# A change to a kernel

A Trainium2 kernel in raw Bass. Each change is traced through the code before it is run; then its result is given, and at the end why.

## The inputs

From the reference program:

~~~python
kernel_name = 'mk_gnn_ffn_d4_gnn_r8_32a928'
~~~

The reference program's inputs, by name, type and shape:

~~~text
x: float32 [256, 768]
src: int32 [4096]
dst: int32 [4096]
edge_type_3: int32 [4096]
L0_gnn_query_embs: float32 [8, 64, 768]
L0_gnn_W_rel1: float32 [3, 768, 768]
L0_gnn_W_root1: float32 [768, 768]
L0_gnn_b1: float32 [768]
L0_gnn_W_rel2: float32 [3, 768, 768]
L0_gnn_W_root2: float32 [768, 768]
L0_gnn_b2: float32 [768]
L0_gnn_Wg: float32 [768, 1536]
L0_gnn_bg: float32 [768]
L0_gnn_Wq: float32 [768, 1536]
L0_gnn_bq: float32 [768]
L0_ffn_g1: float32 [768]
L0_ffn_b1: float32 [768]
L0_ffn_g2: float32 [768]
L0_ffn_b2: float32 [768]
L0_ffn_Wr: float32 [768]
L0_ffn_br: float32 []
L0_ffn_Wq: float32 [768, 768]
L0_ffn_bq: float32 [768]
L0_ffn_Wk: float32 [768, 768]
L0_ffn_bk: float32 [768]
L0_ffn_Wv: float32 [768, 768]
L0_ffn_bv: float32 [768]
L0_ffn_Wo: float32 [768, 768]
L0_ffn_bo: float32 [768]
L0_ffn_Wm: float32 [768, 768]
L0_ffn_bm: float32 [768]
L0_ffn_W1: float32 [768, 384]
L0_ffn_bf1: float32 [384]
L0_ffn_W2: float32 [384, 768]
L0_ffn_bf2: float32 [768]
L1_gnn_W1: float32 [768, 1024]
L1_gnn_a_src1: float32 [4, 256]
L1_gnn_a_dst1: float32 [4, 256]
L1_gnn_b1: float32 [1024]
L1_gnn_g1: float32 [1024]
L1_gnn_be1: float32 [1024]
L1_gnn_Wr1: float32 [768, 1024]
L1_gnn_br1: float32 [1024]
L1_gnn_W2: float32 [1024, 768]
L1_gnn_a_src2: float32 [1, 768]
L1_gnn_a_dst2: float32 [1, 768]
L1_gnn_b2: float32 [768]
L1_gnn_g2: float32 [768]
L1_gnn_be2: float32 [768]
L1_gnn_Wr2: float32 [1024, 768]
L1_gnn_br2: float32 [768]
L1_ffn_Wr: float32 [8, 768]
L1_ffn_Wi: float32 [8, 384, 768]
L1_ffn_bi: float32 [8, 384]
L1_ffn_Wo: float32 [8, 768, 384]
L1_ffn_bo: float32 [8, 768]
L2_gnn_W1: float32 [1024, 768]
L2_gnn_att_src1: float32 [8, 128]
L2_gnn_att_dst1: float32 [8, 128]
L2_gnn_b1: float32 [1024]
L2_gnn_W2: float32 [768, 1024]
L2_gnn_att_src2: float32 [1, 768]
L2_gnn_att_dst2: float32 [1, 768]
L2_gnn_b2: float32 [768]
L2_ffn_gate_w: float32 [8, 768]
L2_ffn_gate_b: float32 [8]
L2_ffn_W1: float32 [8, 768, 768]
L2_ffn_B1: float32 [8, 768]
L2_ffn_W3: float32 [8, 768, 768]
L2_ffn_B3: float32 [8, 768]
L2_ffn_W2: float32 [8, 384, 768]
L2_ffn_B2: float32 [8, 768]
L2_ffn_Ws1: float32 [768, 768]
L2_ffn_Bs1: float32 [768]
L2_ffn_Ws3: float32 [768, 768]
L2_ffn_Bs3: float32 [768]
L2_ffn_Ws2: float32 [384, 768]
L2_ffn_Bs2: float32 [768]
L3_gnn_W: float32 [64, 64]
L3_gnn_attn_l: float32 [1, 12, 64]
L3_gnn_attn_r: float32 [1, 12, 64]
L3_gnn_W_res: float32 [64, 64]
L3_ffn_W_qkv: float32 [2304, 768]
L3_ffn_b_qkv: float32 [2304]
L3_ffn_W_gate: float32 [8, 768]
L3_ffn_b_gate: float32 [8]
L3_ffn_A: float32 [8, 16, 768]
L3_ffn_B_lora: float32 [8, 2304, 16]
L3_ffn_W_proj: float32 [768, 768]
L3_ffn_b_proj: float32 [768]
~~~

## The kernel

This version passes the check below. Parts that the changes do not touch are left out, as marked.

~~~python
from contextlib import ExitStack
import concourse.bass as bass
from concourse import mybir
P = 128
F32 = mybir.dt.float32
BF16 = mybir.dt.bfloat16
I32 = mybir.dt.int32
I16 = mybir.dt.int16
ALU = mybir.AluOpType
ACT = mybir.ActivationFunctionType
AX = mybir.AxisListType
N = 256
D = 768
KT = 6
NSLOT = 4
SLOT = 4608
NROW = 3
BIG = -1.0e30
NEDGE_T = 32
COLS = {}
MARKS = []
def _cols():
    at = 0
    for name, n in [
        ("g0b1", 6), ("g0b2", 6), ("g0bg", 6), ("g0bq", 6),
        ("f0g1", 6), ("f0b1", 6), ("f0g2", 6), ("f0b2", 6), ("f0Wr", 6), ("f0bq", 6), ("f0bk", 6),
        ("f0bf1", 3), ("f0br", 1),
        ("g1g1", 8), ("g1be1", 8), ("g1br1", 8),
        ("f1bi", 24), ("f1Wr", 48),
        ("f2gw", 48), ("f2gb", 8), ("f2B1", 48), ("f2B3", 48), ("f2Bs1", 6), ("f2Bs3", 6),
        ("g3BD", 256), ("f3bq", 6), ("f3bk", 6), ("f3gw", 48), ("f3gb", 8),
        ("ident", 128), ("iota", 768), ("pidx", 2), ("lt8", 64), ("eps", 1),
    ]:
        COLS[name] = (at, n)
        at += n
    return at
NCOL = _cols()
class Queue:
    def __init__(self, sem):
        self.sem, self.count, self.items = sem, 0, []
    def do(self, fn, *after):
        self.count += 1
        self.items.append((after, fn, self.sem, 1))
        return (self.sem, self.count)
    def quiet(self, fn, *after):
        self.items.append((after, fn, None, 0))
    def dma(self, fn, sem, *after):
        self.items.append((after, fn, sem, 16))
    def emit(self, eng):
        seen = {}
        for after, fn, sem, inc in self.items:
            for s, v in after:
                if seen.get(id(s), 0) < v:
                    eng.wait_ge(s, v)
                    seen[id(s)] = v
            ins = fn(eng)
            if sem is not None:
                ins.then_inc(sem, inc)
class Bank:
    def __init__(self, t):
        self.t, self.free = t, ()
class Slot:
    def __init__(self, ap, sem):
        self.ap, self.sem, self.loads, self.free = ap, sem, 0, ()
def build(nc, dr, out, dbg=None):
    ctx = ExitStack()
    with ctx:
        def sb(name, n, dt=F32):
            return ctx.enter_context(nc.sbuf_tensor(name, [P, n], dt))
        def newsem(name):
            return ctx.enter_context(nc.semaphore(name))
        banks = [Bank(ctx.enter_context(nc.psum_tensor(f"ps{i}", [P, 512], F32))) for i in range(8)]
        ring = [Slot(sb(f"w{i}", SLOT), newsem(f"s_w{i}")) for i in range(NSLOT)]
        rows = [Slot(sb(f"r{i}", 1024), newsem(f"s_r{i}")) for i in range(NROW)]
        X = sb("X", 1536)
        XN = sb("XN", 1536)
        XTt = sb("XT", 1536)
        cp = sb("cp", NCOL)
        Cn = sb("Cn", 512)
        NM = sb("NM", 512)
        C1 = sb("C1", 512)
        NM1 = sb("NM1", 512)
        AhTt = sb("AhT", 1536)
        SM = sb("SM", 3072)
        WK = sb("WK", 18432)
        s_v, s_s, s_g, s_t = newsem("s_v"), newsem("s_s"), newsem("s_g"), newsem("s_t")
        s_x, s_c, s_e, s_q, s_out, s_dbg = (newsem(n) for n in ("s_x", "s_c", "s_e", "s_q", "s_out", "s_dbg"))
        V, S, G, T, L = Queue(s_v), Queue(s_s), Queue(s_g), Queue(s_t), Queue(None)
        L2 = S
        x3 = X[:, :].rearrange("p (m f) -> p m f", m=2)
        xn3 = XN[:, :].rearrange("p (m f) -> p m f", m=2)
        XT = XTt[:, :].rearrange("p (k n) -> p k n", k=KT)
        AhT = AhTt[:, :].rearrange("p (r k n) -> p r k n", r=3, k=2)
        Cn3, NM3, C13, NM13 = (t[:, :].rearrange("p (m s) -> p m s", m=2) for t in (Cn, NM, C1, NM1))
        def col(name, i=0, n=None):
            a, w = COLS[name]
            return cp[:, a + i:a + i + (w - i if n is None else n)]
        ident = col("ident")
        sm_at = [0]
        def small(n):
            a = sm_at[0]
            sm_at[0] += n
            assert sm_at[0] <= 3072
            return SM[:, a:a + n]
        def wk(_at, **kw):
            n = 1
            for v in kw.values():
                n *= v
            names = list(kw)
            v = WK[:, _at:_at + n]
            if len(names) == 1:
                return v
            return v.rearrange("p (%s) -> p %s" % (" ".join(names), " ".join(names)),
                               **{k: kw[k] for k in names[:-1]})
        turn = [0, 0]
        def load(name, width, index=None):
            s = ring[turn[0] % NSLOT]
            turn[0] += 1
            src = dr[name] if index is None else dr[name][index]
            L.dma(lambda e, s=s, src=src: e.dma_start(s.ap[:, 0:width], src), s.sem, *s.free)
            s.loads += 1
            s.tok = (s.sem, 16 * s.loads)
            return s
        def wv(s, a, kt, n):
            return s.ap[:, a:a + kt * n].rearrange("p (k n) -> p k n", k=kt)
        def load_row(name, width, parts=None):
            s = rows[turn[1] % NROW]
            turn[1] += 1
            if parts is None:
                L.dma(lambda e, s=s: e.dma_start(s.ap[:, 0:width], dr[name].partition_broadcast(P)), s.sem, *s.free)
            else:
                L.dma(lambda e, s=s: e.dma_start(s.ap[0:parts, 0:width], dr[name]), s.sem, *s.free)
            s.loads += 1
            s.tok = (s.sem, 16 * s.loads)
            return s
        bt = [0]
        def bank():
            b = banks[bt[0] % 8]
            bt[0] += 1
            return b
        def mm(b, o, pairs, after, first=True, last=True):
            n = len(pairs)
            tok = None
            for i, pr_ in enumerate(pairs):
                l, r = pr_[0], pr_[1]
                a = tuple(after) + tuple(b.free) if i == 0 else ()
                a += tuple(pr_[2:])
                fn = lambda e, l=l, r=r, st=(i == 0 and first), sp=(i == n - 1 and last): e.matmul(
                    o, l, r, start=st, stop=sp, skip_group_check=not (first and last))
                if i == n - 1:
                    tok = T.do(fn, *a)
                else:
                    T.quiet(fn, *a)
            return tok
        def tr(b, o, i, after):
            n = i.shape[0]
            return T.do(lambda e: e.transpose(o, i, ident[0:n, 0:n]), *after, *b.free)
        ev = [0]
        def copy(o, i, *after):
            ev[0] += 1
            if ev[0] % 2:
                return S.do(lambda e: e.activation(o, i, ACT.Copy), *after)
            return V.do(lambda e: e.tensor_copy(o, i), *after)
        def act(o, i, f, *after, bias=0.0, scale=1.0, accum=None):
            kw = dict(bias=bias, scale=scale)
            if accum is not None:
                kw["accum_out"] = accum
            return S.do(lambda e: e.activation(o, i, f, **kw), *after)
        def tt(o, a, b, op, *after, q=None):
            return (q or V).do(lambda e: e.tensor_tensor(o, a, b, op), *after)
        def ts(o, a, s1, s2, op0, op1, *after, q=None):
            if op1 is None:
                return (q or V).do(lambda e: e.tensor_scalar(o, a, s1, None, op0), *after)
            return (q or V).do(lambda e: e.tensor_scalar(o, a, s1, s2, op0, op1), *after)
        def stt(o, a, s, b, op0, op1, *after):
            return V.do(lambda e: e.scalar_tensor_tensor(out=o, in0=a, scalar=s, in1=b, op0=op0, op1=op1), *after)
        def red(o, a, op, *after, negate=None):
            if negate:
                return V.do(lambda e: e.tensor_reduce(o, a, AX.X, op, negate=True), *after)
            return V.do(lambda e: e.tensor_reduce(o, a, AX.X, op), *after)
        def ln(src, dst, F, after, dst_free=()):
            half = F // 2
            ag = small(4).rearrange("p (m a) -> p m a", m=2)
            rs = small(2)
            sts = [small(12), small(12)]
            for m in range(2):
                for c in range(2):
                    t = V.do(lambda e, m=m, c=c: e.bn_stats(
                        sts[m][:, 6 * c:6 * c + 6], src[:, m, c * half:(c + 1) * half]), *per_tile(after, m))
                t = V.do(lambda e, m=m: e.bn_aggr(ag[:, m, :], sts[m]), t)
            t = act(rs, ag[:, :, 1], ACT.Sqrt, t, bias=col("eps"))
            t = V.do(lambda e: e.reciprocal(rs, rs), t)
            return [V.do(lambda e, m=m: e.tensor_scalar(
                dst[:, m, 0:F], src[:, m, 0:F], ag[:, m, 0:1], rs[:, m:m + 1], ALU.subtract, ALU.mult), t, *dst_free)
                for m in range(2)]
        def per_tile(after, m):
            return after[m] if isinstance(after, tuple) else after
        def to_T(src, kt, dst, after, evac=None, dst_free=()):
            bs = [bank() for _ in range(kt // 2)]
            for m in range(2):
                for k in range(kt):
                    b, h = bs[k // 2], (k % 2) * 256
                    t = tr(b, b.t[:, h + m * P:h + (m + 1) * P], src[:, m, k * P:(k + 1) * P], per_tile(after, m))
                    if m and k % 2:
                        b.tok = t
            toks = []
            for k in range(0, kt, 2):
                b = bs[k // 2]
                if evac is not None:
                    r = [evac(k + h, b.t[:, h * 256:h * 256 + 256], b.tok) for h in range(2)]
                    b.free = tuple(r)
                    toks += r
                else:
                    t = copy(dst[:, k:k + 2, :], b.t[:, :].rearrange("p (k n) -> p k n", k=2), b.tok, *dst_free)
                    b.free = (t,)
                    toks += [t, t]
            return toks
        def lin_node(lhs, after, w, wtok, n, evac, extra=None):
            toks, t = [], None
            for m in range(2):
                for c0 in range(0, n, 512):
                    c1 = min(n, c0 + 512)
                    b = bank()
                    o = b.t[:, 0:c1 - c0]
                    pairs = [(l[:, m * P:(m + 1) * P], r[:, c0:c1]) for l, r in zip(lhs, w)]
                    if extra is not None:
                        pairs.append(extra(m, c0, c1))
                    t = mm(b, o, pairs, tuple(after) + tuple(wtok))
                    r = evac(m, c0, c1, o, t)
                    b.free = (r,)
                    toks.append(r)
            return toks, t
        def lin_T(w, f, rhs, after, n=256):
            b = bank()
            o = b.t[:, 0:n]
            t = mm(b, o, [(l[:, f * P:(f + 1) * P], r) for l, r in zip(w, rhs)], after)
            return b, o, t
        def pair(lt, *more):
            return ([lt[0], *more], [lt[1], *more])
        def tiles(v, k):
            return [v[:, i, :] for i in range(k)]
# ... lines 242 to 247 left out
        qT = wk(0, k=6, n=512)
        L.dma(lambda e: e.dma_start(wk(0, n=3072), dr["queries"]), s_q)
        lt = ln(x3, xn3, D, [(s_x, 16), ctok])
# ... lines 251 to 255 left out
        NB = 4
# ... lines 257 to 279 left out
        for j in range(6):
# ... lines 281 to 283 left out
            crt.append(a)
        qgT = wk(3072, k=6, n=512)
        w = load("Wgq", SLOT)
        wt = tiles(wv(w, 0, 6, 768), 6)
        qgt = []
        for f in range(6):
            b, o, t = lin_T(wt, f, tiles(qT, 6), [w.tok, (s_q, 16)], n=512)
            t2 = act(qgT[:, f, :], o, ACT.Identity, t, ctok, bias=col("g0bg", f, 1))
            b.free = (t2,)
            qgt.append(t2)
        w.free = (t,)
        a = red(cnt, wk(13056, j=6, n=256), ALU.add, *crt)
        a = tt(Cn3, Cr[:, 0, :, :], Cr[:, 1, :, :], ALU.add, *crt)
        ctot = tt(Cn3, Cn3, Cr[:, 2, :, :], ALU.add, a)
        a = ts(cnt, cnt, 1.0, None, ALU.max, None, ctot)
        a = V.do(lambda e: e.reciprocal(cnt, cnt), a)
        Cj = wk(13056, j=6, n=256)
        a = tt(Cj, Cj, cnt.unsqueeze(2).broadcast_to((P, 6, 256)), ALU.mult, a)
        aht = []
        for r in range(3):
            b = bank()
            for k in range(2):
                for m in range(2):
                    t = tr(b, b.t[:, k * 256 + m * P:k * 256 + (m + 1) * P], Cr[:, r, m, k * P:(k + 1) * P], (a,))
            t = copy(AhT[:, r, :, :], b.t[:, :].rearrange("p (k n) -> p k n", k=2), t)
            b.free = (t,)
            aht.append(t)
        nmt = ts(NM[:, :], Cn[:, :], 0.0, BIG, ALU.is_equal, ALU.mult, ctot)
        t = V.do(lambda e: e.tensor_copy(C1[:, :], Cn[:, :]), ctot)
        for m in range(2):
            t = tt(C13[:, m, m * P:(m + 1) * P], C13[:, m, m * P:(m + 1) * P], ident, ALU.add, t, ctok)
        c1t = ts(NM1[:, :], C1[:, :], 0.0, BIG, ALU.is_equal, ALU.mult, t)
        MARKS.append(("L0gnn", len(T.items)))
        hT = wk(6144, k=6, n=256)
        hgT = wk(7680, k=6, n=256)
        qiT = wk(9216, k=6, n=256)
        aT = wk(10752, k=6, n=256)
        ahT = wk(12288, r=3, k=6, n=256)
        TB = [wk(12288 + 2048 * i, n=32, l=64) for i in range(3)]
        def rgcn(hN, hNt, hTin, hTt, rel, root, bcol, out_free):
            at = {}
            for r in range(3):
                for f in range(6):
                    if f % 2 == 0:
                        b = bank()
                    h = (f % 2) * 256
                    t = mm(b, b.t[:, h:h + 256],
                           [(hN[:, k, f * P:(f + 1) * P], AhT[:, r, k, :]) for k in range(2)], [*hNt, *aht])
                    if f % 2:
                        t = copy(ahT[:, r, f - 1:f + 1, :], b.t[:, :].rearrange("p (k n) -> p k n", k=2), t,
                                 *out_free)
                        b.free = (t,)
                        at[r, f] = at[r, f - 1] = t
            bs = [bank() for _ in range(3)]
            for i in range(4):
                w = load(root, SLOT) if i == 0 else load(rel, SLOT, i - 1)
                W = wv(w, 0, 6, 768)
                for f in range(6):
                    b, h = bs[f // 2], (f % 2) * 256
                    for k in range(6):
                        rhs = hTin[:, k, :] if i == 0 else ahT[:, i - 1, k, :]
                        aft = []
                        if k == 0:
                            aft = [w.tok] + (list(b.free) + list(hTt) if i == 0 else [])
                        if i > 0 and f == 0:
                            aft.append(at[i - 1, k])
                        fn = lambda e, b=b, h=h, W=W, k=k, f=f, rhs=rhs, st=(i == 0 and k == 0 and f % 2 == 0), \
                            sp=(i == 3 and k == 5): e.matmul(
                            b.t[:, h:h + 256], W[:, k, f * P:(f + 1) * P], rhs, start=st, stop=sp,
                            skip_group_check=True)
                        if k == 5:
                            t = T.do(fn, *aft)
                        else:
                            T.quiet(fn, *aft)
                    if i == 3:
                        if f % 2 == 0:
                            prev = t
                w.free = (t,)
            toks = []
            for f in range(6):
                b, h = bs[f // 2], (f % 2) * 256
                r = act(hT[:, f, :], b.t[:, h:h + 256], ACT.Relu, t, bias=col(bcol, f, 1))
                toks.append(r)
                b.free = (r,)
            return toks, t
        tbf = [()] * 3
        tbi = [0]
        def gate(ht):
            w = load("Wgh", SLOT)
            wt = tiles(wv(w, 0, 6, 768), 6)
            hgt = []
            for f in range(6):
                b, o, t = lin_T(wt, f, tiles(hT, 6), [w.tok, *ht])
                r = act(hgT[:, f, :], o, ACT.Copy, t)
                b.free = (r,)
                hgt.append(r)
            w.free = (t,)
            qit = []
            for f in range(6):
                for bb in range(8):
                    i = tbi[0] % 3
                    tbi[0] += 1
                    B = TB[i]
                    hv = hgT[:, f, bb * 32:(bb + 1) * 32].unsqueeze(2).broadcast_to((P, 32, 64))
                    qv = qgT[:, f, bb * 64:(bb + 1) * 64].unsqueeze(1).broadcast_to((P, 32, 64))
                    q2 = qT[:, f, bb * 64:(bb + 1) * 64].unsqueeze(1).broadcast_to((P, 32, 64))
                    t = tt(B, hv, qv, ALU.add, hgt[f], qgt[f], *tbf[i], q=G)
                    t = act(B, B, ACT.Sigmoid, t)
                    t = tt(B, B, q2, ALU.mult, t)
                    t = red(qiT[:, f, bb * 32:(bb + 1) * 32], B, ALU.add, t)
                    tbf[i] = (t,)
                qit.append(t)
            wa = load("Wqh", SLOT)
            wb = load("Wqq", SLOT)
            wt = tiles(wv(wa, 0, 6, 768), 6) + tiles(wv(wb, 0, 6, 768), 6)
            at = []
            for f in range(6):
                b, o, t = lin_T(wt, f, tiles(hT, 6) + tiles(qiT, 6), [wa.tok, wb.tok, *ht, *qit])
                r = act(aT[:, f, :], o, ACT.Sigmoid, t, bias=col("g0bq", f, 1))
                b.free = (r,)
                at.append(r)
            wa.free = wb.free = (t,)
            r = act(qiT, qiT, ACT.Tanh, t)
            r = tt(qiT, qiT, hT, ALU.subtract, r, t)
            r = tt(qiT, qiT, aT, ALU.mult, r, *at)
            r = tt(hT, hT, qiT, ALU.add, r, t)
            return r
        ht, _ = rgcn(xn3, lt, XT, xtt, "Wrel1", "Wroot1", "g0b1", [])
        r = gate(ht)
        hnt = []
        for m in range(2):
            for c in range(2):
                b = bank()
                for k in range(3):
                    f = c * 3 + k
                    t = tr(b, b.t[:, k * P:(k + 1) * P], hT[:, f, m * P:(m + 1) * P], (r,))
                t = copy(xn3[:, m, c * 384:(c + 1) * 384], b.t[:, 0:384], t)
                b.free = (t,)
                hnt.append(t)
        last_red = [x for y in tbf for x in y]
        ht, _ = rgcn(xn3, hnt, hT, [r], "Wrel2", "Wroot2", "g0b2", last_red)
        r = gate(ht)
        xt = []
        for m in range(2):
            for c in range(2):
                b = bank()
                for k in range(3):
                    f = c * 3 + k
                    t = tr(b, b.t[:, k * P:(k + 1) * P], hT[:, f, m * P:(m + 1) * P], (r,))
                xv = x3[:, m, c * 384:(c + 1) * 384]
                t = tt(xv, xv, b.t[:, 0:384], ALU.add, t)
                b.free = (t,)
                xt.append(t)
        ndbg = [0]
        dbg_after = []
        def snapshot(toks):
            if dbg is None:
                return []
            i = ndbg[0]
            ndbg[0] += 1
            L.dma(lambda e: e.dma_start(dbg[i].rearrange("(m p) f -> p m f", p=P), x3), s_dbg, *toks)
            return [(s_dbg, 16 * ndbg[0])]
        xt = list(xt) + snapshot(xt)
        def attention(qTv, kTv, vv, after, E0, ctx_out):
            Eb = [wk(E0 + 512 * i, m=2, n=256) for i in range(3)]
# ... lines 449 to 452 left out
            def scores(h):
                p, k = (h % 2) * 64, h // 2
                b = bank()
                for m in range(2):
                    t = mm(b, b.t[:, m * 256:(m + 1) * 256],
                           [(qTv[p:p + 64, k, m * P:(m + 1) * P], kTv[p:p + 64, k, :])], after)
                mx, sm = small(2), small(2)
# ... lines 460 to 462 left out
                E = Eb[h % 3]
# ... lines 464 to 471 left out
            def turn_p(h):
                b = bank()
                E = Eb[h % 3]
                for k in range(2):
                    for m in range(2):
                        t = tr(b, b.t[:, k * 256 + m * P:k * 256 + (m + 1) * P], E[:, m, k * P:(k + 1) * P],
                               (st[h],))
                efree[h % 3] = (t,)
                t = copy(Pb[h % 3], b.t[:, :].rearrange("p (k n) -> p k n", k=2), t, *pfree[h % 3])
                b.free = (t,)
                st[h] = t
# ... lines 483 to 504 left out
        lt = ln(x3, xn3, D, xt)
        HN = wk(0, m=2, f=768)
# ... lines 507 to 514 left out
        b.free = (srt,)
# ... lines 516 to 520 left out
        b.free = (t,)
# ... lines 522 to 542 left out
        b.free = (mrt,)
# ... lines 544 to 548 left out
        b.free = (mtt,)
# ... lines 550 to 566 left out
        for name, dst, bc in (("f0Wq", qA, "f0bq"), ("f0Wk", kA, "f0bk")):
# ... lines 568 to 576 left out
        rb = load_row("f0bv", 768)
        vt, t = lin_node(tiles(nT, 6), nt, tiles(wv(w, 0, 6, 768), 6), [w.tok], 768,
                         lambda m, c0, c1, p, t: tt(vA[:, m, c0:c1], p, rb.ap[:, c0:c1], ALU.add, t, rb.tok))
        w.free, rb.free = (t,), tuple(vt)
# ... lines 581 to 583 left out
        rb = load_row("f0bom", 768, parts=2)
# ... lines 585 to 589 left out
        wo.free = wm.free = rb.free = (t,)
        lt = ln(hx, xn3, D, ot)
# ... lines 592 to 603 left out
        rb = load_row("f0bf2", 768)
        t = tt(x3, x3, hx, ALU.add, *ot)
        t = tt(x3, x3, rb.ap[:, 0:768].unsqueeze(1).broadcast_to((P, 2, 768)), ALU.add, t, rb.tok)
        rb.free = (t,)
        xt, t = lin_node(tiles(gT, 3), gt, w2, [], 768, lambda m, c0, c1, p, tk, t=t: tt(
            x3[:, m, c0:c1], x3[:, m, c0:c1], p, ALU.add, tk, t))
        w.free = (t,)
        xt = list(xt) + snapshot(xt)
        def ttr(o, a, b, op0, op1, init, acc, *after):
            return V.do(lambda e: e.tensor_tensor_reduce(o, a, b, 1.0, init, op0, op1, acc), *after)
        def head_dots(xl, H, C, row_s, row_d, after, tmp):
            res = []
            t = None
# ... lines 617 to 633 left out
        def gat(H, C, xl, xlt, row_s, row_d, Cm, NMm, cmt, E0, o_evac, free=(), during=None):
            tmp = WK[:, E0:E0 + 3072]
            (asr, ast), (ads, adt) = head_dots(xl, H, C, row_s, row_d, [*xlt, *free], tmp)
            E = wk(E0, m=2, h=H, n=256)
            PT = [wk(E0 + 2 * H * 256 + 512 * i, k=2, n=256) for i in range(3)]
            F = [wk(E0 + 2 * H * 256 + 1536 + 512 * i, m=2, n=256) for i in range(3)]
# ... lines 640 to 664 left out
            def soft(h):
                Fh = F[h % 3]
                for m in range(2):
                    act(Fh[:, m, :], E[:, m, h, :], ACT.Exp, t1, t2, r, *ffree[h % 3], bias=b1[:, m, h:h + 1])
                    a = act(E[:, m, h, :], E[:, m, h, :], ACT.Exp, bias=b2[:, m, h:h + 1], scale=0.2)
                a = tt(E[:, :, h, :], E[:, :, h, :], Fh, ALU.max, a)
                ffree[h % 3] = (a,)
                for m in range(2):
                    et[h] = ttr(E[:, m, h, :], E[:, m, h, :], Cm[:, m, :], ALU.mult, ALU.add, 0.0,
                                den[:, m, h:h + 1], a)
            def turn_p(h):
                b = bank()
                for k in range(2):
                    for m in range(2):
                        t = tr(b, b.t[:, k * 256 + m * P:k * 256 + (m + 1) * P], E[:, m, h, k * P:(k + 1) * P],
                               (et[h],))
                t = copy(PT[h % 3], b.t[:, :].rearrange("p (k n) -> p k n", k=2), t, *pfree[h % 3])
                b.free = (t,)
                pt[h] = t
# ... lines 684 to 711 left out
            return toks, t
        def scale_evac(dst, C):
            def f(m, h0, h1, c0, c1, p, den, toks):
                if c1 - c0 < C:
                    return V.do(lambda e: e.tensor_scalar(dst[:, m, c0:c1], p, den[:, h0:h0 + 1], None, ALU.mult),
                                *toks)
                n = h1 - h0
                return tt(dst[:, m, h0 * C:h1 * C].rearrange("p (h c) -> p h c", h=n),
                          p.rearrange("p (h c) -> p h c", h=n),
                          den[:, h0:h1].unsqueeze(2).broadcast_to((P, n, C)), ALU.mult, *toks)
            return f
        def bcast2(row, n):
            return row.ap[:, 0:n].unsqueeze(1).broadcast_to((P, 2, n))
        MARKS.append(("L1gnn", len(T.items)))
        lt = ln(x3, xn3, D, xt)
        xtt = to_T(xn3, KT, XT, pair(lt))
        xl = wk(0, m=2, f=1024)
# ... lines 729 to 737 left out
        def skip1():
            for c in range(2):
                w = load("g1Wr1", 3072, c)
                wt = tiles(wv(w, 0, 6, 512), 6)
                for f in range(4):
                    b, o, t = lin_T(wt, f, tiles(XT, 6), [w.tok, *xtt])
                    r = act(rT[:, c * 4 + f, :], o, ACT.Identity, t, bias=col("g1br1", c * 4 + f, 1))
                    b.free = (r,)
                    rt.append(r)
                w.free = (t,)
# ... lines 748 to 751 left out
        rb = load_row("g1b1", 1024)
        t = tt(o1, o1, bcast2(rb, 1024), ALU.add, *ot, rb.tok)
        rb.free = (t,)
        lt = ln(o1, o1, 1024, [t])
# ... lines 756 to 759 left out
        xl = wk(2048, m=2, f=768)
# ... lines 761 to 767 left out
        def skip2():
            ws = [load("g1Wr2", 3072, c) for c in range(2)]
            wt = [x for w in ws for x in tiles(wv(w, 0, 4, 768), 4)]
            rb = load_row("g1br2", 768)
            r2t, t = lin_node(tiles(h1T, 8), [h1t], wt, [w.tok for w in ws], 768,
                              lambda m, c0, c1, p, t: tt(x3[:, m, c0:c1], x3[:, m, c0:c1], p, ALU.add, t, *lt))
            for w in ws:
                w.free = (t,)
            r2t = tt(x3, x3, bcast2(rb, 768), ALU.add, *r2t, rb.tok)
            rb.free = (r2t,)
            r2.append(r2t)
# ... lines 779 to 782 left out
        rb = load_row("g1b2", 768)
        t = tt(o1, o1, bcast2(rb, 768), ALU.add, *ot, rb.tok)
        rb.free = (t,)
        lt = ln(o1, o1, 768, [t])
        rb = load_row("g1g2", 768)
        t = tt(o1, o1, bcast2(rb, 768), ALU.mult, *lt, rb.tok)
        rb.free = (t,)
        rb = load_row("g1be2", 768)
        t = tt(o1, o1, bcast2(rb, 768), ALU.add, t, rb.tok)
        rb.free = (t,)
        t = tt(x3, x3, o1, ALU.add, t, *r2)
        xt = [t] + snapshot([t])
# ... lines 795 to 808 left out
        def gate_logits(wname, xT, xtt):
            b = bank()
            wvw = col(wname).rearrange("p (k e) -> p k e", k=6)
            for m in range(2):
                t = mm(b, b.t[:, 8 * m:8 * m + 8],
                       [(xT[:, k, m * P:(m + 1) * P], wvw[:, k, :]) for k in range(6)], xtt)
            return b, b.t[:, 0:16].rearrange("p (m e) -> p m e", m=2), t
        def softmax8(z, t):
            mx, sm = small(2), small(2)
            t = red(mx, z, ALU.max, t)
            t = tt(z, z, mx.unsqueeze(2).broadcast_to((P, 2, 8)), ALU.subtract, t)
            t = act(z, z, ACT.Exp, t)
            return sm, t
        def norm8(z, w, sm, t):
            t = red(sm, w, ALU.add, t)
            t = V.do(lambda e: e.reciprocal(sm, sm), t)
            return tt(z, z, sm.unsqueeze(2).broadcast_to((P, 2, 8)), ALU.mult, t)
        def comb_T(comb, n, t, at):
            b = bank()
            for m in range(2):
                t2 = mm(b, b.t[0:n, m * P:(m + 1) * P], [(comb[:, m, :], ident)], [t])
            o = wk(at, n=256)
            r = V.do(lambda e: e.tensor_copy(o[0:n, :], b.t[0:n, 0:256]), t2)
            b.free = (r,)
            return o, r
        MARKS.append(("L1ffn", len(T.items)))
        lt = ln(x3, xn3, D, xt)
        xtt = to_T(xn3, KT, XT, pair(lt))
        b, z, t = gate_logits("f1Wr", XT, xtt)
        lg = small(16).rearrange("p (m e) -> p m e", m=2)
        t = V.do(lambda e, z=z: e.tensor_copy(lg, z), t)
        b.free = (t,)
        sel, t = top2(lg, 8, t)
        sm, t = softmax8(lg, t)
        t = tt(lg, lg, sel, ALU.mult, t)
        cbt = norm8(lg, lg, sm, t)
        comb = lg
        cT, cTt = comb_T(comb, 8, cbt, 0)
        rb = load_row("f1bo", 768, parts=8)
        xt = [None] * 4
        for m in range(2):
            for ci, (c0, c1) in enumerate(((0, 512), (512, 768))):
                b = bank()
                t = mm(b, b.t[:, 0:c1 - c0], [(cT[0:8, m * P:(m + 1) * P], rb.ap[0:8, c0:c1])], [cTt, rb.tok])
                xt[2 * m + ci] = tt(x3[:, m, c0:c1], x3[:, m, c0:c1], b.t[:, 0:c1 - c0], ALU.add, t, *lt)
                b.free = (xt[2 * m + ci],)
        rb.free = (t,)
        gbuf = [wk(256 + 768 * i, k=3, n=256) for i in range(2)]
        gfree = [(), ()]
        pend = []
        def down(w, w2, gv, gt, comb, e, gi):
            idx = [0]
            def evac(m, c0, c1, p, t):
                i = idx[0]
                idx[0] += 1
                xv = x3[:, m, c0:c1]
                xt[i] = stt(xv, p, comb[:, m, e:e + 1], xv, ALU.mult, ALU.add, t, xt[i], cbt) if comb is not None \
                    else tt(xv, xv, p, ALU.add, t, xt[i])
                return xt[i]
            _, t = lin_node(tiles(gv, 3), gt, w2, [w.tok], 768, evac)
            gfree[gi] = (t,)
            w.free = (t,)
        for e in range(8):
            w = load("f1W", SLOT, e)
            w1 = tiles(wv(w, 0, 6, 384), 6)
            w2 = tiles(wv(w, 2304, 3, 768), 3)
            gv = gbuf[e % 2]
            gt = []
            for f in range(3):
                b, o, t = lin_T(w1, f, tiles(XT, 6), [w.tok, *xtt])
                r = act(gv[:, f, :], o, ACT.Gelu, t, *gfree[e % 2], bias=col("f1bi", e * 3 + f, 1))
                b.free = (r,)
                gt.append(r)
            if pend:
                down(*pend.pop())
            pend.append((w, w2, gv, gt, comb, e, e % 2))
        down(*pend.pop())
        xt = list(xt) + snapshot(xt)
        MARKS.append(("L2gnn", len(T.items)))
        lt = ln(x3, xn3, D, xt)
        xtt = to_T(xn3, KT, XT, pair(lt))
        xl = wk(0, m=2, f=1024)
        xlt = []
        for c in range(2):
            w = load("g2W1", 3072, c)
            a, t = lin_node(tiles(XT, 6), xtt, tiles(wv(w, 0, 6, 512), 6), [w.tok], 512,
                            lambda m, c0, c1, p, t, c=c: copy(xl[:, m, c * 512:(c + 1) * 512], p, t, *xt[:4]))
            w.free = (t,)
            xlt += a
        rs, rd = load_row("g2as1", 1024), load_row("g2ad1", 1024)
        o1 = wk(2048, m=2, f=1024)
        ot, t = gat(8, 128, xl, xlt, rs, rd, Cn3, NM3, [nmt], 6144, scale_evac(o1, 128))
        rb = load_row("g2b1", 1024)
        t = tt(o1, o1, bcast2(rb, 1024), ALU.add, *ot, rb.tok)
        rb.free = (t,)
        h1T = wk(4096, k=8, n=256)
        nt = to_T(o1, 8, h1T, [t], evac=lambda k, p, t: act(h1T[:, k, :], p, ACT.Relu, t))
        xl = wk(0, m=2, f=768)
        ws = [load("g2W2", 3072, c) for c in range(2)]
        wt = [x for w in ws for x in tiles(wv(w, 0, 4, 768), 4)]
        xlt, t = lin_node(tiles(h1T, 8), nt, wt, [w.tok for w in ws], 768,
                          lambda m, c0, c1, p, t: copy(xl[:, m, c0:c1], p, t, *ot))
        for w in ws:
            w.free = (t,)
        rs, rd = load_row("g2as2", 768), load_row("g2ad2", 768)
        o1 = wk(2048, m=2, f=768)
        ot, t = gat(1, 768, xl, xlt, rs, rd, Cn3, NM3, [nmt], 6144, scale_evac(o1, 768))
        rb = load_row("g2b2", 768)
        t = tt(o1, o1, bcast2(rb, 768), ALU.add, *ot, rb.tok)
        rb.free = (t,)
        t = tt(x3, x3, o1, ALU.add, t)
        xt = [t] + snapshot([t])
        MARKS.append(("L2ffn", len(T.items)))
        lt = ln(x3, xn3, D, xt)
        xtt = to_T(xn3, KT, XT, pair(lt))
        b, z, t = gate_logits("f2gw", XT, xtt)
        sc = small(16).rearrange("p (m e) -> p m e", m=2)
        t = V.do(lambda e, z=z: e.tensor_copy(sc, z), t)
        b.free = (t,)
        sm, t = softmax8(sc, t)
        t = norm8(sc, sc, sm, t)
        sg = small(16).rearrange("p (m e) -> p m e", m=2)
        t = tt(sg, sc, col("f2gb").unsqueeze(1).broadcast_to((P, 2, 8)), ALU.add, t)
        gs = small(8).rearrange("p (m g) -> p m g", m=2)
        t = red(gs, sg.rearrange("p m (g a) -> p m g a", a=2), ALU.add, t)
        keep, t = top2(gs, 4, t)
        t = ts(keep, keep, 1.0, -BIG, ALU.subtract, ALU.mult, t)
        for m in range(2):
            t = tt(sg[:, m, :].rearrange("p (g a) -> p g a", a=2), sg[:, m, :].rearrange("p (g a) -> p g a", a=2),
                   keep[:, m, :].unsqueeze(2).broadcast_to((P, 4, 2)), ALU.add, t)
        sel, t = top2(sg, 8, t)
        comb9 = small(18).rearrange("p (m e) -> p m e", m=2)
        t = V.do(lambda e: e.memset(comb9[:, :, 8:9], 1.0), t)
        cbt = tt(comb9[:, :, 0:8], sc, sel, ALU.mult, t)
        cT, cTt = comb_T(comb9, 9, cbt, 0)
        rb = load_row("f2B2", 768, parts=9)
        xt = [None] * 4
        for m in range(2):
            for ci, (c0, c1) in enumerate(((0, 512), (512, 768))):
                b = bank()
                t = mm(b, b.t[:, 0:c1 - c0], [(cT[0:9, m * P:(m + 1) * P], rb.ap[0:9, c0:c1])], [cTt, rb.tok])
                xt[2 * m + ci] = tt(x3[:, m, c0:c1], x3[:, m, c0:c1], b.t[:, 0:c1 - c0], ALU.add, t, *lt)
                b.free = (xt[2 * m + ci],)
        rb.free = (t,)
        hb = [wk(256 + 3072 * i, k=6, n=256) for i in range(2)]
        sb2 = [wk(256 + 3072 * i + 1536, k=3, n=256) for i in range(2)]
        gb2 = [wk(256 + 3072 * i + 2304, k=3, n=256) for i in range(2)]
        gfree[:] = [(), ()]
        hfree = [(), ()]
        pend = []
        for e in range(9):
            i = e % 2
            n1, n3 = ("f2Ws1", "f2Ws3") if e == 8 else ("f2W1", "f2W3")
            wa = load(n1, SLOT, None if e == 8 else e)
            wb = load(n3, SLOT, None if e == 8 else e)
            wta, wtb = tiles(wv(wa, 0, 6, 768), 6), tiles(wv(wb, 0, 6, 768), 6)
            b1 = (lambda f: col("f2Bs1", f, 1)) if e == 8 else (lambda f, e=e: col("f2B1", e * 6 + f, 1))
            b3 = (lambda f: col("f2Bs3", f, 1)) if e == 8 else (lambda f, e=e: col("f2B3", e * 6 + f, 1))
            H = hb[i]
            r1 = []
            for f in range(6):
                b, o, t = lin_T(wta, f, tiles(XT, 6), [wa.tok, *xtt])
                r = act(H[:, f, :], o, ACT.Identity, t, *hfree[i], bias=b1(f))
                b.free = (r,)
                r1.append(r)
# ... lines 974 to 977 left out
            for f in range(6):
                b, o, t = lin_T(wtb, f, tiles(XT, 6), [wb.tok])
                r = stt(H[:, f, :], o, b3(f), H[:, f, :], ALU.add, ALU.mult, t, r1[f])
                b.free = (r,)
                r3.append(r)
            wb.free = (t,)
            hg, hl, sg_, gv = H[:, 0:3, :], H[:, 3:6, :], sb2[i], gb2[i]
            t = ts(hg, hg, 7.0, None, ALU.min, None, *r3)
            t1 = act(sg_, hg, ACT.Sigmoid, t, *hfree[i], scale=1.702)
            t = ts(hl, hl, 7.0, -7.0, ALU.min, ALU.max, *r3)
            t = V.do(lambda e_, hl=hl, hg=hg: e_.scalar_tensor_tensor(
                out=hl, in0=hl, scalar=1.0, in1=hg, op0=ALU.add, op1=ALU.mult), t, t1)
            t = tt(gv, hl, sg_, ALU.mult, t, t1, *gfree[i])
            hfree[i] = (t,)
            wc = load("f2Ws2" if e == 8 else "f2W2", 2304, None if e == 8 else e)
            pend.append((wc, tiles(wv(wc, 0, 3, 768), 3), gv, [t], comb9 if e < 8 else None, e, i))
        down(*pend.pop())
        xt = list(xt) + snapshot(xt)
        MARKS.append(("L3gnn", len(T.items)))
        lt = ln(x3, xn3, D, xt)
        xtt = to_T(xn3, KT, XT, pair(lt))
        ft = wk(0, m=2, f=768)
        res = wk(1536, m=2, f=768)
        BD = col("g3BD")
        ftt = []
        rtt = []
        for m in range(2):
            for k in range(6):
                if k % 2 == 0:
                    b = bank()
                h = (k % 2) * 256
                t = mm(b, b.t[:, h:h + 256], [(XT[:, k, m * P:(m + 1) * P], BD)], [*xtt, ctok])
                if k % 2:
                    pv = b.t[:, :].rearrange("p (k a n) -> p k a n", k=2, a=2)
                    c0 = (k - 1) * P
                    fo = ft[:, m, c0:c0 + 256].rearrange("p (k n) -> p k n", k=2)
                    ro = res[:, m, c0:c0 + 256].rearrange("p (k n) -> p k n", k=2)
                    t1 = act(fo, pv[:, :, 0, :], ACT.Copy, t, *xt[:4])
                    t2 = V.do(lambda e, ro=ro, pv=pv: e.tensor_copy(ro, pv[:, :, 1, :]), t, t1, *xt[:4])
                    b.free = (t1, t2)
                    ftt.append(t1)
                    rtt.append(t2)
        rs, rd = load_row("g3al", 768), load_row("g3ar", 768)
        o1 = wk(3072, m=2, f=768)
        ot, t = gat(12, 64, ft, ftt, rs, rd, Cn3, NM3, [nmt], 4608, scale_evac(o1, 64))
# ... lines 1023 to 1025 left out
        xt = [t] + snapshot([t])
        MARKS.append(("L3ffn", len(T.items)))
        lt = ln(x3, xn3, D, xt)
# ... lines 1029 to 1032 left out
        b.free = (t,)
# ... lines 1034 to 1055 left out
        b.free = (adTt,)
        LB = wl.ap[:, 768:3072]
# ... lines 1058 to 1060 left out
        for j, (dst, bc) in enumerate(((qA, "f3bq"), (kA, "f3bk"))):
# ... lines 1062 to 1070 left out
        rb = load_row("f3bv", 768)
# ... lines 1072 to 1074 left out
        w.free, wl.free, rb.free = (t,), (t,), tuple(vt)
# ... lines 1076 to 1078 left out
        rb = load_row("f3bp", 768)
        t = tt(x3, x3, bcast2(rb, 768), ALU.add, rb.tok, *lt)
        xt, t = lin_node(tiles(ct, 6), ctt, tiles(wv(w, 0, 6, 768), 6), [w.tok], 768,
                         lambda m, c0, c1, p, tk, t=t: tt(x3[:, m, c0:c1], x3[:, m, c0:c1], p, ALU.add, tk, t))
# ... lines 1083 to 1090 left out
        def _(e):
            L.emit(e)
        @block.scalar
        def _(e):
            S.emit(e)
        @block.vector
        def _(e):
            V.emit(e)
        @block.gpsimd
        def _(e):
            G.emit(e)
        @block.tensor
        def _(e):
            T.emit(e)
def _lay(i):
    import numpy as np
    def W(w):
        k, n = w.shape
        return w.reshape(k // P, P, n).transpose(1, 0, 2).reshape(P, -1)
    def C(v):
        return np.asarray(v).reshape(-1, P).T
    def wide(v):
        v = np.asarray(v).reshape(-1)
        return np.broadcast_to(v, (P, v.size))
# ... lines 1115 to 1143 left out
    def eo(w):
        return np.concatenate([w[..., ::2], w[..., 1::2]], -1)
# ... lines 1146 to 1157 left out
    BD = np.zeros((P, 256), np.float32)
# ... lines 1159 to 1181 left out
DEBUG = False
def kernel(**inputs):
    import concourse.bacc as _bacc
    from concourse.bass_utils import run_bass_kernel_spmd as _run
    nc = _bacc.Bacc("TRN2", target_bir_lowering=False, num_devices=1)
    arrays = _lay(inputs)
    dr = {k: nc.dram_tensor(k + "_in", v.shape, mybir.dt.from_np(v.dtype), kind="ExternalInput").ap()
          for k, v in arrays.items()}
    out = nc.dram_tensor("out", (N, D), F32, kind="ExternalOutput").ap()
    dbg = nc.dram_tensor("dbg", (8, N, D), F32, kind="ExternalOutput").ap() if DEBUG else None
    build(nc, dr, out, dbg)
    r = _run(nc, [{k + "_in": v for k, v in arrays.items()}], core_ids=[0])
    return r.results[0]["out"]
~~~

## The check

Each version is built for the chip and then run in the instruction-level simulator with its race detector on. The run must end, and the outputs must be finite and agree with the reference within bounds. A version can fail by a data race, a semaphore race, a deadlock, NaN or inf, wrong values, a read of memory that it has not written, or a refusal by the build. The simulator fills memory that was never written with NaN and refuses most reads of bytes that still belong to an earlier tile.

## Change 1, to the kernel above

~~~diff
--- before.py
+++ after.py
@@ -17,6 +17,8 @@
 NROW = 3
 BIG = -1.0e30
 NEDGE_T = 32
+GADD = 8
+GPE = (0, 1, 2)
 COLS = {}
 MARKS = []
 def _cols():
@@ -69,7 +71,8 @@
             return ctx.enter_context(nc.sbuf_tensor(name, [P, n], dt))
         def newsem(name):
             return ctx.enter_context(nc.semaphore(name))
-        banks = [Bank(ctx.enter_context(nc.psum_tensor(f"ps{i}", [P, 512], F32))) for i in range(8)]
+        PS = ctx.enter_context(nc.psum_tensor("PS", [P, 4096], F32))
+        banks = [Bank(PS[:, 512 * i:512 * (i + 1)]) for i in range(8)]
         ring = [Slot(sb(f"w{i}", SLOT), newsem(f"s_w{i}")) for i in range(NSLOT)]
         rows = [Slot(sb(f"r{i}", 1024), newsem(f"s_r{i}")) for i in range(NROW)]
         X = sb("X", 1536)
@@ -315,11 +318,13 @@
         c1t = ts(NM1[:, :], C1[:, :], 0.0, BIG, ALU.is_equal, ALU.mult, t)
         MARKS.append(("L0gnn", len(T.items)))
         hT = wk(6144, k=6, n=256)
-        hgT = wk(7680, k=6, n=256)
-        qiT = wk(9216, k=6, n=256)
-        aT = wk(10752, k=6, n=256)
+        qiT = wk(7680, k=6, n=256)
+        hgT = XN[:, :].rearrange("p (k n) -> p k n", k=KT)
+        aT = XT
         ahT = wk(12288, r=3, k=6, n=256)
-        TB = [wk(12288 + 2048 * i, n=32, l=64) for i in range(3)]
+        NTB = 4
+        TB = [wk(9216 + 2048 * i, n=32, l=64) for i in range(NTB)]
+        SP3 = [PS[:, 1024 * (i + 1):1024 * (i + 2)].rearrange("p (n l) -> p n l", l=64) for i in range(3)]
         def rgcn(hN, hNt, hTin, hTt, rel, root, bcol, out_free):
             at = {}
             for r in range(3):
@@ -366,33 +371,58 @@
                 toks.append(r)
                 b.free = (r,)
             return toks, t
-        tbf = [()] * 3
-        tbi = [0]
-        def gate(ht):
+        def gate(ht, xn_free):
             w = load("Wgh", SLOT)
             wt = tiles(wv(w, 0, 6, 768), 6)
             hgt = []
             for f in range(6):
                 b, o, t = lin_T(wt, f, tiles(hT, 6), [w.tok, *ht])
-                r = act(hgT[:, f, :], o, ACT.Copy, t)
+                r = act(hgT[:, f, :], o, ACT.Copy, t, *xn_free)
                 b.free = (r,)
                 hgt.append(r)
             w.free = (t,)
-            qit = []
-            for f in range(6):
-                for bb in range(8):
-                    i = tbi[0] % 3
-                    tbi[0] += 1
-                    B = TB[i]
-                    hv = hgT[:, f, bb * 32:(bb + 1) * 32].unsqueeze(2).broadcast_to((P, 32, 64))
-                    qv = qgT[:, f, bb * 64:(bb + 1) * 64].unsqueeze(1).broadcast_to((P, 32, 64))
-                    q2 = qT[:, f, bb * 64:(bb + 1) * 64].unsqueeze(1).broadcast_to((P, 32, 64))
-                    t = tt(B, hv, qv, ALU.add, hgt[f], qgt[f], *tbf[i], q=G)
-                    t = act(B, B, ACT.Sigmoid, t)
-                    t = tt(B, B, q2, ALU.mult, t)
-                    t = red(qiT[:, f, bb * 32:(bb + 1) * 32], B, ALU.add, t)
-                    tbf[i] = (t,)
-                qit.append(t)
+            tbf = [()] * NTB
+            spf = [tuple(x for i in (2 * j + 2, 2 * j + 3) for x in banks[i].free) for j in range(3)]
+            qit = [[] for _ in range(6)]
+            prod, part = {}, {}
+            NBK = 48
+            def finish(i):
+                f, bb = divmod(i, 8)
+                dst = qiT[:, f, bb * 32:(bb + 1) * 32]
+                if i in part:
+                    b, t = part[i]
+                    r = red(dst, b.t.rearrange("p (n l) -> p n l", l=16), ALU.add, t)
+                    b.free = (r,)
+                else:
+                    r = red(dst, TB[i % NTB], ALU.add, prod[i])
+                    tbf[i % NTB] = (r,)
+                qit[f] = [r]
+            for i in range(NBK):
+                f, bb = divmod(i, 8)
+                B = TB[i % NTB]
+                hv = hgT[:, f, bb * 32:(bb + 1) * 32].unsqueeze(2).broadcast_to((P, 32, 64))
+                qv = qgT[:, f, bb * 64:(bb + 1) * 64].unsqueeze(1).broadcast_to((P, 32, 64))
+                q2 = qT[:, f, bb * 64:(bb + 1) * 64].unsqueeze(1).broadcast_to((P, 16, 64))
+                ta = tt(B, hv, qv, ALU.add, hgt[f], qgt[f], *tbf[i % NTB], q=V if i % GADD == GADD - 1 else G)
+                for h in range(2):
+                    j = (2 * i + h) % 3
+                    Bh = B[:, 16 * h:16 * (h + 1), :]
+                    t = act(SP3[j], Bh, ACT.Sigmoid, ta, *spf[j])
+                    t = tt(Bh, SP3[j], q2, ALU.mult, t)
+                    spf[j] = (t,)
+                prod[i] = t
+                if i % 4 in GPE:
+                    b = banks[i % 2]
+                    t = mm(b, b.t, [(ident, B[:, :, 16 * c:16 * (c + 1)]) for c in range(4)], [t])
+                    tbf[i % NTB] = (t,)
+                    part[i] = (b, t)
+                if i >= 2:
+                    finish(i - 2)
+            finish(NBK - 2)
+            finish(NBK - 1)
+            for j in range(3):
+                banks[2 * j + 2].free = banks[2 * j + 3].free = spf[j]
+            qit = [x for y in qit for x in y]
             wa = load("Wqh", SLOT)
             wb = load("Wqq", SLOT)
             wt = tiles(wv(wa, 0, 6, 768), 6) + tiles(wv(wb, 0, 6, 768), 6)
@@ -407,9 +437,9 @@
             r = tt(qiT, qiT, hT, ALU.subtract, r, t)
             r = tt(qiT, qiT, aT, ALU.mult, r, *at)
             r = tt(hT, hT, qiT, ALU.add, r, t)
-            return r
+            return r, qit
         ht, _ = rgcn(xn3, lt, XT, xtt, "Wrel1", "Wroot1", "g0b1", [])
-        r = gate(ht)
+        r, gl = gate(ht, [])
         hnt = []
         for m in range(2):
             for c in range(2):
@@ -420,9 +450,9 @@
                 t = copy(xn3[:, m, c * 384:(c + 1) * 384], b.t[:, 0:384], t)
                 b.free = (t,)
                 hnt.append(t)
-        last_red = [x for y in tbf for x in y]
+        last_red = gl
         ht, _ = rgcn(xn3, hnt, hT, [r], "Wrel2", "Wroot2", "g0b2", last_red)
-        r = gate(ht)
+        r, gl = gate(ht, [])
         xt = []
         for m in range(2):
             for c in range(2):
@@ -843,16 +873,17 @@
         t = tt(lg, lg, sel, ALU.mult, t)
         cbt = norm8(lg, lg, sm, t)
         comb = lg
-        cT, cTt = comb_T(comb, 8, cbt, 0)
-        rb = load_row("f1bo", 768, parts=8)
         xt = [None] * 4
-        for m in range(2):
-            for ci, (c0, c1) in enumerate(((0, 512), (512, 768))):
-                b = bank()
-                t = mm(b, b.t[:, 0:c1 - c0], [(cT[0:8, m * P:(m + 1) * P], rb.ap[0:8, c0:c1])], [cTt, rb.tok])
-                xt[2 * m + ci] = tt(x3[:, m, c0:c1], x3[:, m, c0:c1], b.t[:, 0:c1 - c0], ALU.add, t, *lt)
-                b.free = (xt[2 * m + ci],)
-        rb.free = (t,)
+        def biases(comb, n, row):
+            cT, cTt = comb_T(comb, n, cbt, 0)
+            rb = load_row(row, 768, parts=n)
+            for m in range(2):
+                for ci, (c0, c1) in enumerate(((0, 512), (512, 768))):
+                    b = bank()
+                    t = mm(b, b.t[:, 0:c1 - c0], [(cT[0:n, m * P:(m + 1) * P], rb.ap[0:n, c0:c1])], [cTt, rb.tok])
+                    xt[2 * m + ci] = tt(x3[:, m, c0:c1], x3[:, m, c0:c1], b.t[:, 0:c1 - c0], ALU.add, t, *lt)
+                    b.free = (xt[2 * m + ci],)
+            rb.free = (t,)
         gbuf = [wk(256 + 768 * i, k=3, n=256) for i in range(2)]
         gfree = [(), ()]
         pend = []
@@ -879,20 +910,22 @@
                 r = act(gv[:, f, :], o, ACT.Gelu, t, *gfree[e % 2], bias=col("f1bi", e * 3 + f, 1))
                 b.free = (r,)
                 gt.append(r)
+            if e == 0:
+                biases(comb, 8, "f1bo")
             if pend:
                 down(*pend.pop())
             pend.append((w, w2, gv, gt, comb, e, e % 2))
         down(*pend.pop())
-        xt = list(xt) + snapshot(xt)
+        xt0 = list(xt) + snapshot(xt)
         MARKS.append(("L2gnn", len(T.items)))
-        lt = ln(x3, xn3, D, xt)
+        lt = ln(x3, xn3, D, xt0)
         xtt = to_T(xn3, KT, XT, pair(lt))
         xl = wk(0, m=2, f=1024)
         xlt = []
         for c in range(2):
             w = load("g2W1", 3072, c)
             a, t = lin_node(tiles(XT, 6), xtt, tiles(wv(w, 0, 6, 512), 6), [w.tok], 512,
-                            lambda m, c0, c1, p, t, c=c: copy(xl[:, m, c * 512:(c + 1) * 512], p, t, *xt[:4]))
+                            lambda m, c0, c1, p, t, c=c: copy(xl[:, m, c * 512:(c + 1) * 512], p, t, *xt0[:4]))
             w.free = (t,)
             xlt += a
         rs, rd = load_row("g2as1", 1024), load_row("g2ad1", 1024)
@@ -917,9 +950,9 @@
         t = tt(o1, o1, bcast2(rb, 768), ALU.add, *ot, rb.tok)
         rb.free = (t,)
         t = tt(x3, x3, o1, ALU.add, t)
-        xt = [t] + snapshot([t])
+        xt0 = [t] + snapshot([t])
         MARKS.append(("L2ffn", len(T.items)))
-        lt = ln(x3, xn3, D, xt)
+        lt = ln(x3, xn3, D, xt0)
         xtt = to_T(xn3, KT, XT, pair(lt))
         b, z, t = gate_logits("f2gw", XT, xtt)
         sc = small(16).rearrange("p (m e) -> p m e", m=2)
@@ -940,16 +973,7 @@
         comb9 = small(18).rearrange("p (m e) -> p m e", m=2)
         t = V.do(lambda e: e.memset(comb9[:, :, 8:9], 1.0), t)
         cbt = tt(comb9[:, :, 0:8], sc, sel, ALU.mult, t)
-        cT, cTt = comb_T(comb9, 9, cbt, 0)
-        rb = load_row("f2B2", 768, parts=9)
-        xt = [None] * 4
-        for m in range(2):
-            for ci, (c0, c1) in enumerate(((0, 512), (512, 768))):
-                b = bank()
-                t = mm(b, b.t[:, 0:c1 - c0], [(cT[0:9, m * P:(m + 1) * P], rb.ap[0:9, c0:c1])], [cTt, rb.tok])
-                xt[2 * m + ci] = tt(x3[:, m, c0:c1], x3[:, m, c0:c1], b.t[:, 0:c1 - c0], ALU.add, t, *lt)
-                b.free = (xt[2 * m + ci],)
-        rb.free = (t,)
+        xt[:] = [None] * 4
         hb = [wk(256 + 3072 * i, k=6, n=256) for i in range(2)]
         sb2 = [wk(256 + 3072 * i + 1536, k=3, n=256) for i in range(2)]
         gb2 = [wk(256 + 3072 * i + 2304, k=3, n=256) for i in range(2)]
@@ -989,6 +1013,8 @@
                 out=hl, in0=hl, scalar=1.0, in1=hg, op0=ALU.add, op1=ALU.mult), t, t1)
             t = tt(gv, hl, sg_, ALU.mult, t, t1, *gfree[i])
             hfree[i] = (t,)
+            if e == 0:
+                biases(comb9, 9, "f2B2")
             wc = load("f2Ws2" if e == 8 else "f2W2", 2304, None if e == 8 else e)
             pend.append((wc, tiles(wv(wc, 0, 3, 768), 3), gv, [t], comb9 if e < 8 else None, e, i))
         down(*pend.pop())
~~~

### Trace

1. The hunks in order, no judgement.
 - Constants `GADD = 8` and `GPE = (0, 1, 2)`.
 - The eight PSUM tensors become one `PS` of [P, 4096] F32; `banks[i].t` is its columns 512*i to 512*(i+1).
 - `qiT` moves to WK 7680; `hgT` becomes a view of `XN`, `aT` becomes `XT`; `TB` has four buffers from WK 9216; `SP3[0..2]` are views of PS columns 1024(i+1) to 1024(i+2).
 - `gate` is rewritten: `tbf` and `spf` tokens, sigmoid from SBUF into PSUM in halves, product back to SBUF, for three of four blocks an identity matmul into `banks[i % 2]`, and `finish` delayed by two trips.
 - `gate` returns `(r, qit)`; `last_red = gl`.
 - The bias code of both expert layers goes into `biases`, called at `e == 0`; `xt` is carried as `xt0` between.

2. PSUM map. 4096 fp32 are 16 KiB per partition, the whole of PSUM. `SP3[0]` is columns 1024 to 2047, banks 2 and 3; `SP3[1]` banks 4 and 5; `SP3[2]` banks 6 and 7. Banks 0 and 1 remain for the identity matmuls. No `bank()` call occurs inside the 48-trip loop, so the rotation does not mix in. After it, banks 2 to 7 get `spf[j]` as `free`.

3. WK map. `hT` is 6144 to 7680, `qiT` 7680 to 9216, `TB` 9216 to 17408, under 18432. `ahT` is 12288 to 16896 and overlaps TB1 to TB3. Does a `TB` write overtake the matmuls that read `ahT`? `ta` waits for `hgt[f]`, an ACT token following a `Wgh` matmul, which follows all rgcn matmuls on the PE; the Trainium skill, on the TensorE, says MATMULs start and complete in program order. Closed. In the second rgcn, the `ahT` copies wait for `*out_free`, which is `gl`: the last reduction of each `f`, later on V than every product and after every identity matmul that it consumed. Closed.

4. Aliases. Is `XN` still being read when `hgT` is written? Its last readers are rgcn matmuls, earlier on the PE than the `t` that `act(hgT[:, f, :], o, ACT.Copy, t, *xn_free)` waits for; the empty `xn_free` costs nothing. `XT` as `aT` is written after the `Wqh`/`Wqq` matmuls, later than rgcn's reads of XT. The copies into `xn3` after gate one wait for transposes that wait for `r`, which lies behind all blocks' adds. These aliases hold.

5. The sigmoid and product. For i=0: h=0 uses j=0, h=1 uses j=1; for i=1: j=2, then j=0. The act into `SP3[0]` waits `*spf[0]`, the token of the product that read it. Initial `spf` is the `free` of the pair of banks. A half has 16*64 = 1024 fp32, exactly two banks. `q2` is [P, 16, 64], matching `Bh`. Product: one PSUM input, one SBUF input, on V, legal.

6. Identity matmul. `ident` with `B[:, :, 16*c:16*(c+1)]`, 32*16 = 512 columns, four accumulated, one bank: out[n, l] is the sum over c of B[n, 16c+l], and the reduction over l=16 completes the sum of 64. Value and size are right; start falls on c=0 only.

7. TB reuse. Slot 0: i=0, next i=4. `tbf[0] = (t,)` is the matmul's token, set at i=0, and the add at i=4 waits for it. Slot 3: i=3 has no matmul; `finish(3)` at i=5 sets `tbf[3]`, used at i=7. Good.

8. Bank reuse in 0 and 1. Does the next matmul into a bank wait for the reduction reading it? `mm` takes `tuple(after) + tuple(b.free)` when it is called. `b.free = (r,)` is set only in `finish`. Order in the body: first `if i % 4 in GPE:` with `mm`, then `if i >= 2: finish(i - 2)`.
 - i=0: bank 0, matmul 0, `part[0]`. No finish.
 - i=1: bank 1. No finish.
 - i=2: 2 % 4 is in GPE, bank 2 % 2 = 0. `mm` is called now; `banks[0].free` is still the token from before the loop, as `finish(0)` comes a few lines later. Then `finish(0)` puts the reduction of bank 0 on V.

9. Does some other wait order them? Matmul 2 waits for `[t]`, the second product of block 2 on V, and the stale token. On V, red(0) is queued after that product. So the product's increment releases matmul 2 at the same moment as V goes on to red(0). red(0) waits only for matmul 0's token, long past. Matmul 2 with start overwrites bank 0 while red(0) reads it: nothing orders read before write. Neither `tbf` nor `spf` concerns bank 0.

10. A middle trip: i=4 uses bank 0; the last user is i=2, whose `finish(2)` is called at i=4 after the `mm`. The same hole. i=5 uses bank 1, previous user i=1, finished at i=3: ordered. i=6 uses bank 0, previous i=4, finished at i=6 after `mm`: hole again. The last ones, i=44 and i=46, repeat it. So all even reuses are exposed, in both gates. The Trainium skill's PSUM page adds that a TensorE write and a VectorE read of one bank × quadrant at once raise PSUM_COLLISION, and that hardware does not arbitrate.

11. The rest. `biases` runs at e=0, before the first `down` at e=1, so `xt[i]` is filled; `xt[:] = [None] * 4` keeps the same list that `down` and `biases` close over; `cbt` and `lt` are read late and are the current ones. cT at WK 0 to 256 stays below `gbuf` and `hb` at 256. Lines 974 to 977 are left out, but at e=0 `pend` is empty. Partly omitted helpers do not bear on the finding.

12. Weighing. Build-time legality shows no refusal in the printed lines. The unordered pair, matmul 2 against red(0) on bank 0, is present on every schedule from the third trip of the first gate. With the race detector on, it is expected to be reported before wrong sums could be compared. The forecast is a data race.

Verdict before the run: it fails with a data race (chance of passing: 4 in 100).

### Result

The version failed with a data race.

~~~text
PsumBankConflict: PSUM bank conflict (core 0): DVE READ(PS) and the earlier PE WRITE(PS) both use PSUM bank 0, partitions 0-31, and nothing orders them: the earlier instruction is PE instruction #480 and engine DVE is only synchronized with PE instructions through #472.
Prior Instruction I-4727 :  PE Matmult out=[dt.float32@PS_set:[[4096, 128], [1, 512]]] in=[dt.float32@WK_set+13360:[[18432, 128], [64, 32], [1, 16]], dt.float32@cp_set+654:[[1617, 128], [1, 128]]] start_tensor_calc=False stop_tensor_calc=True tile_size=(128, 128) tile_position=(0, 0)  update:S[s_t]++1
Current Instruction I-1586 : DVE TensorReduce wait:S[s_t]>=111 out=[dt.float32@WK_set+7680:[[18432, 128], [1, 32]]] in=[dt.float32@PS_set:[[4096, 128], [16, 32], [1, 16]]] op=AluOpType.add axis=AxisListType.X  update:S[s_v]++1
~~~

## Trying a fix

Step 8 found it. Matmult I-4727 reads WK+13360, `TB[2]` at c=3, the close of block 2's group. TensorReduce I-1586 into WK+7680 is red(0); `s_t` >= 111 covers PE #472, eight matmuls before #480. `finish(i - 2)` must set `b.free` before `mm` collects it.

~~~diff
--- before.py
+++ after.py
@@ -412,4 +412,6 @@
                     spf[j] = (t,)
                 prod[i] = t
+                if i >= 2:
+                    finish(i - 2)
                 if i % 4 in GPE:
                     b = banks[i % 2]
@@ -417,6 +419,4 @@
                     tbf[i % NTB] = (t,)
                     part[i] = (b, t)
-                if i >= 2:
-                    finish(i - 2)
             finish(NBK - 2)
             finish(NBK - 1)
~~~

Every even reuse of bank 0 now waits for the reduction two blocks back, and bank 1's earlier reduction stays recorded in time. No cycle arises: red(i-2) needs only matmul i-2 or product i-2, both queued earlier. `tbf[3]` is still set before its next add, and no memory is added. The remaining risk is a second fault hidden behind this early stop, in the PSUM views of `SP3` or the moved biases; the traced tokens there hold, so passing is likely. Chance of passing: 88 in 100.

The patched version passed the check.

By the patched code, the identity matmuls of each even block from block 2 on wait for the reduction two blocks back, and the check no longer reports the pair; the patched version was not run on a chip. The patch cures the fault and adds no more order than bank 0 needs. It gives up only the unsafe overlap of those matmuls with that reduction; `finish` still lags by two blocks.

## Why change 1 failed

The rule is in the message and in the Trainium skill's PSUM page: accesses of two engines to one bank and quadrant have to be ordered. By that page a collision raises `PSUM_COLLISION`, and colliding reads mostly return wrong data. Here the matmul may also overwrite the partial sums before they are reduced. Before the change the blocks stayed in `TB`, and `tbf[i] = (t,)` stored each reduction's token before that buffer's next add.

The trace in hindsight. The forecast of a data race was right, by the real cause. Steps 8 and 9 decided it, and the message names that very pair.

Recounted, step 10 holds: bank 0 is used at i=0, 2, 4, 6 and so on to 44 and 46, and in the failing version each earlier user is finished only after the next `mm`. Bank 1 is used at i=1, 5, 9 and so on to 45, with `finish` two trips after each use.

Step 11 touches left-out lines 974 to 977 and says so. The pass of the patched version settles, for this check, the alias, `TB` and `biases` questions closed in steps 3 to 7 and 11.

To carry over. When a software-pipelined loop rotates PSUM banks or other buffers through a token stored at consumption, check that the consumer of the buffer's previous contents is queued, and its token stored, before the next writer copies that token, unless another wait orders the two accesses; compare the lag with the number of buffers trip by trip.
